# A change to a kernel

A Trainium2 kernel in raw Bass for eight cores. Each change is traced through the code before it is run; then its result is given, and at the end why.

## The inputs

From the reference program:

~~~python
kernel_name = 'mk_hybrid_d1_jaxref_1024_b73a17'
~~~

The reference program's inputs, by name, type and shape, before any split over the cores:

~~~text
L0_attn_a_inputs: float32 [8, 2048, 1024]
L0_attn_a_W_qkv: float32 [1024, 3072]
L0_attn_a_W_out: float32 [1024, 1024]
L0_attn_b_Wq: float32 [1024, 1024]
L0_attn_b_Wk: float32 [1024, 1024]
L0_attn_b_Wv: float32 [1024, 1024]
L0_attn_b_Wo: float32 [1024, 1024]
L0_attn_b_lq1: float32 [64]
L0_attn_b_lk1: float32 [64]
L0_attn_b_lq2: float32 [64]
L0_attn_b_lk2: float32 [64]
L0_attn_b_ln_g: float32 [128]
L0_attn_b_ln_b: float32 [128]
L0_ffn_w1: float32 [4096, 1024]
L0_ffn_conv_w: float32 [4096, 1, 3]
L0_ffn_conv_b: float32 [4096]
L0_ffn_w2: float32 [1024, 4096]
~~~

## The kernel

This version passes the check below. Parts that the changes do not touch are left out, as marked.

~~~python
import numpy as np
import ml_dtypes
from contextlib import ExitStack
import concourse.bass as bass
import concourse.mybir as mybir
from concourse.bass_utils import run_bass_kernel_spmd
F32 = mybir.dt.float32
BF16 = mybir.dt.bfloat16
FP8 = mybir.dt.float8e4
OP = mybir.AluOpType
AF = mybir.ActivationFunctionType
AX = mybir.AxisListType
NCORES = 8
NTOK = 2048
D = 1024
TT = NTOK // 128
DC = D // 128
DH = 4096
HC = DH // 128
TCH = 256
NTC = NTOK // TCH
NI = TCH // 128
LN_EPS = 1e-5
MAGIC = 12582912.0
LAM_INIT = float(0.8 - 0.6 * np.exp(-0.3 * 12))
ENGS = ("sync", "vector", "scalar", "tensor", "gpsimd")
def free_ap(t, off, dims):
    return bass.AP(t, off, [[t.ap().ap[0][0], 128]] + dims)
def rows_ap(t, rows, dims):
    return bass.AP(t, 0, [[t.ap().ap[0][0], rows]] + dims)
def barrier(eng, me, S, k):
    if me != "sync":
        eng.drain()
    eng.sem_inc(S["bar_" + me], 1)
    for o in ENGS:
        eng.wait_ge(S["bar_" + o], k)
PRING = 8
class Plan:
    def __init__(self, which):
        self.causal = which == "a"
        self.sizes = (4, 8, 12, 16) if self.causal else (16, 16, 16, 16)
        self.starts = [sum(self.sizes[:k]) for k in range(4)]
        self.hp = sum(self.sizes)
        self.steps = DC * self.hp
        self.pitch = 4 if self.causal else 6
        self.gw = 65 if self.causal else 129
        self.vst = 16 * 65 if self.causal else 8 * 129
        self.epi = (6, 14, 26, 42) if self.causal else (18, 34, 50, 66)
        self.otr = (8, 16, 28, 44) if self.causal else (28, 40, 56, 74)
        self.nrm, self.btr, self.bbc = (34, 35, 36) if self.causal else (49, 51, 53)
        self.small = 1 if self.causal else 0
        self.pv = {}
        for c in range(DC):
            for s0, nk in zip(self.starts, self.sizes):
                d = {4: 2, 8: 3}.get(nk, 4)
                for i in range(nk):
                    p = c * self.hp + s0 + 2 + d + i * (nk - d) // nk
                    self.pv.setdefault(p, []).append(c * self.hp + s0 + i)
    def step(self, n):
        c, o = divmod(n, self.hp)
        gr = max(k for k in range(4) if self.starts[k] <= o)
        i = o - self.starts[gr]
        if not self.causal:
            return c, gr, i, i, 0
        return (c, gr, i, 4 * gr + i, i) if i < 4 else (c, gr, i, i - 4, 0)
    def proj_at(self, p):
        c, o = divmod(p, self.hp)
        k, part = divmod(o, self.pitch)
        return (c + 1, k, part) if c < DC - 1 and k < 8 and part < 4 else None
    def group_at(self, p, table):
        for gr, o in enumerate(table):
            c, rest = divmod(p - o, self.hp)
            if rest == 0 and 0 <= c < DC:
                return 4 * c + gr
        return None
    def acc(self, h, qt):
        if self.causal:
            return h, qt * 65
        return (4 * h + qt) // 3, (4 * h + qt) % 3 * 129
    def wcasts(self, c):
        return 8 + 2 * (c + 1) if c < 2 else 16 + 2 * (c + 1)
def attn_sp(s, g, S, which, src, dst):
    P = Plan(which)
    dr, XIN, WST = g["dr"], g["AXIN"], g["WST"]
    xs, xd = dr[src].tensor, dr[dst].tensor
    wv, ww = (dr["wqkv"], 3 * D) if P.causal else (dr["wv"], D)
    wq, wk = (dr["wqkv"], dr["wqkv"]) if P.causal else (dr["wq"], dr["wk"])
    wo = dr["wouta"] if P.causal else dr["wo"]
    n_w = 0
    def xload(n):
        s.dma_start(XIN[:, (n % 4) * D:(n % 4 + 1) * D],
                    bass.AP(xs, (n % TT) * 128 * D, [[D, 128], [1, D]])
                    ).then_inc(S["ldx%d" % (n % 4)], 16)
    def wload(ap):
        nonlocal n_w
        if n_w >= 2:
            s.wait_ge(S["wcast"], n_w - 1)
        s.dma_start(WST[:, (n_w % 2) * D:(n_w % 2 + 1) * D], ap
                    ).then_inc(S["ldw%d" % (n_w % 2)], 16)
        n_w += 1
    def qk(c):
        for wt, woff in ((wq, 0), (wk, D if P.causal else 0)):
            wload(bass.AP(wt.tensor, woff + c * 128, [[ww, 128], [128 * ww, DC], [1, 128]]))
    for j in range(TT):
        if j >= 4:
            s.wait_ge(S["xn"], j - 3)
        xload(j)
        if j == 3:
            for d in range(DC):
                wload(bass.AP(wv.tensor, d * 128 * ww + (2 * D if P.causal else 0),
                              [[ww, 128], [1, D]]))
        if j == 5:
            qk(0)
        if j == 8:
            qk(1)
    for d in range(DC):
        wload(bass.AP(wo.tensor, d * 128 * D, [[D, 128], [1, D]]))
    for c in range(2, DC):
        qk(c)
    s.wait_ge(S["xn"], TT)
    for j in range(4):
        xload(TT + j)
    for j in range(TT):
        s.wait_ge(S["oadd"], j + 1)
        s.dma_start(bass.AP(xd, j * 128 * D, [[D, 128], [1, D]]),
                    XIN[:, (j % 4) * D:(j % 4 + 1) * D]).then_inc(S["stx%d" % (j % 4)], 16)
        if 2 <= j and j + 2 < TT:
            s.wait_ge(S["stx%d" % ((j - 2) % 4)], 16 * ((j - 2) // 4 + 1))
            xload(TT + j + 2)
    for k in range(4):
        s.wait_ge(S["stx%d" % k], 16 * (TT // 4))
def attn_pe(t, g, S, which):
    P = Plan(which)
    XLNT, VB, OPR, WV, WQK, QT, KT, PR, SQ, CID, CIDF = (
        g[n] for n in ("XLNT", "VB", "OPR", "WV", "WQK", "QT", "KT", "PR", "SQ", "CID", "CIDF"))
    SC = (g["s0"], g["s1"])
    OB = [g[n] for n in (("o0a", "o1a") if P.causal else ("o0b", "o1b", "o2b"))]
    MB = (g["m0" + which], g["m1" + which])
    used = [0, 0]
    def take(b):
        if used[b]:
            t.wait_ge(S["mev%d" % b], used[b])
        used[b] += 1
    def xtr(j):
        t.wait_ge(S["xn"], j + 1)
        if j >= 2:
            t.wait_ge(S["xcol"], j - 1)
        for d in range(DC):
            i = t.transpose(g["xt%d" % (j % 2)][:, d * 128:(d + 1) * 128],
                            g["XB"][:, (j % 2) * D + d * 128:(j % 2) * D + (d + 1) * 128], CID[:])
        i.then_inc(S["xtr"], 1)
    def vproj(j):
# ... lines 153 to 155 left out
        for half in range(2):
            for d in range(DC):
                if j == 0 and half == 0:
                    t.wait_ge(S["wcast"], d + 1)
                i = t.matmul(SC[j % 2][:, half * 512:(half + 1) * 512],
                             XLNT[:, d * NTOK + j * 128:d * NTOK + (j + 1) * 128],
                             WV[:, d * D + half * 512:d * D + (half + 1) * 512],
                             start=(d == 0), stop=(d == DC - 1))
        i.then_inc(S["vproj"], 1)
    def proj(c, k, part):
        tc, w0 = k // 2, (c % 2) * 2 * D + (k % 2) * D
        if part == 0:
            t.wait_ge(S["wcast"], P.wcasts(c))
            take(0)
        for d in (2 * part, 2 * part + 1):
            i = t.matmul(MB[0][:, 0:512], WQK[:, w0 + d * 128:w0 + (d + 1) * 128],
                         XLNT[:, d * NTOK + tc * 512:d * NTOK + (tc + 1) * 512],
                         start=(d == 0), stop=(d == DC - 1))
        if part == 3:
            i.then_inc(S["proj"], 1)
    def norms(c):
        t.wait_ge(S["sq"], 8 * (c + 1))
        take(P.small)
        for k in range(8):
            for q in range(4):
                n = (k % 2) * 16 + k // 2 * 4 + q
                i = t.matmul(MB[P.small][:, 2 * n:2 * n + 2],
                             SQ[:, k * 512 + q * 128:k * 512 + (q + 1) * 128],
                             g["CHALF"][:], start=True, stop=True)
        i.then_inc(S["nrm"], 1)
    def bound_rows(c):
        t.wait_ge(S["nmax"], c + 1)
        take(P.small)
        for k in range(2):
            i = t.transpose(MB[P.small][0:2, k * 128:(k + 1) * 128],
                            g["LC"][:, 16 + 2 * k:18 + 2 * k], CIDF[:])
        i.then_inc(S["btr"], 1)
    def bound_all(c):
        t.wait_ge(S["bdiag"], c + 1)
        take(P.small)
        t.matmul(MB[P.small][:, 0:2], g["ONES"][0:2, :], g["LC"][0:2, 24:26],
                 start=True, stop=True).then_inc(S["bbc"], 1)
    def scores(n):
        c, gr, i, kt, r = P.step(n)
        if n >= 2:
            t.wait_ge(S["exp"], n - 1)
        else:
            t.wait_ge(S["vev"], TT)
        sc, b = SC[n % 2], (c % 2) * NTOK
        for h in range(2):
            mm = t.matmul(sc[:, h * 512 + r * 128:(h + 1) * 512],
                          KT[h * 64:(h + 1) * 64, b + kt * 128:b + (kt + 1) * 128],
                          QT[h * 64:(h + 1) * 64, b + gr * 512 + r * 128:b + (gr + 1) * 512],
                          start=True, stop=True, tile_position=(h * 64, 0))
        mm.then_inc(S["score"], 1)
    def pv(n):
        c, gr, i, kt, r = P.step(n)
        if i == 0:
            if 4 * c + gr:
                t.wait_ge(S["ofree"], 4 * c + gr)
            else:
                t.wait_ge(S["xcol"], TT)
        t.wait_ge(S["exp"], n + 1)
        if P.causal and i < 4:
            t.wait_ge(S["mask"], (4 * c + gr) * 4 + i + 1)
        seen = set()
        for h in range(2):
            for qt in range(r, 4):
                bank, col = P.acc(h, qt)
                v0 = kt * P.vst + ((2 * c + h) if P.causal else c) * P.gw
                mm = t.matmul(OB[bank][:, col:col + P.gw],
                              PR[:, (n % PRING) * 1024 + h * 512 + qt * 128:
                                 (n % PRING) * 1024 + h * 512 + (qt + 1) * 128],
                              VB[:, v0:v0 + P.gw],
                              start=(i == 0 and bank not in seen), stop=False,
                              skip_group_check=True)
                seen.add(bank)
        mm.then_inc(S["pv"], 1)
    def otr(G):
        t.wait_ge(S["onorm"], G + 1)
        take(P.small)
        for qt in range(4):
            i = t.transpose(g["mt"][:, qt * 128:(qt + 1) * 128],
                            g["NB"][:, qt * 128:(qt + 1) * 128], CID[:])
        i.then_inc(S["otr"], 1)
    if not P.causal:
        t.wait_ge(S["lam"], 1)
        take(0)
        t.matmul(MB[0][:, 0:1], g["CONESF"][0:1, :], g["SR2"][0:1, 133:134],
                 start=True, stop=True).then_inc(S["lambc"], 1)
    xtr(0)
    xtr(1)
    for j in range(TT):
        vproj(j)
        if j + 2 < TT:
            xtr(j + 2)
        if j % 4 == 3:
            for k in (j // 2 - 1, j // 2):
                for part in range(4):
                    proj(0, k, part)
    norms(0)
    bound_rows(0)
    bound_all(0)
    for p in range(P.steps + 12):
        if p < P.steps:
            scores(p)
        for n in P.pv.get(p, ()):
            pv(n)
        pj = P.proj_at(p)
        if pj:
            proj(*pj)
        c, o = divmod(p, P.hp)
        if c < DC - 1:
            if o == P.nrm:
                norms(c + 1)
            if o == P.btr:
                bound_rows(c + 1)
            if o == P.bbc:
                bound_all(c + 1)
        G = P.group_at(p, P.otr)
        if G is not None:
            otr(G)
    t.wait_ge(S["wcast"], 3 * DC + 8)
    t.wait_ge(S["exp"], P.steps)
    for j in range(TT):
        t.wait_ge(S["epi"], 4 * (DC - 1) + j // 4 + 1)
        if j >= 2:
            t.wait_ge(S["oadd"], j - 1)
        for half in range(2):
            for c in range(DC):
                i = t.matmul(SC[j % 2][:, half * 512:(half + 1) * 512],
                             OPR[:, c * NTOK + j * 128:c * NTOK + (j + 1) * 128],
                             WV[:, c * D + half * 512:c * D + (half + 1) * 512],
                             start=(c == 0), stop=(c == DC - 1))
        i.then_inc(S["oproj"], 1)
def attn_act(s, g, S, which):
    P = Plan(which)
    VB, PR, LC = g["VB"], g["PR"], g["LC"]
    SC = (g["s0"], g["s1"])
    def xln(j):
        s.wait_ge(S["xrs"], j + 1)
        if j >= 2:
            s.wait_ge(S["xtr"], j - 1)
        s.activation(g["XB"][:, (j % 2) * D:(j % 2 + 1) * D],
                     g["AXIN"][:, (j % 4) * D:(j % 4 + 1) * D], AF.Identity,
                     scale=g["RS"][:, j % 2:j % 2 + 1],
                     bias=g["RS"][:, 2 + j % 2:3 + j % 2]).then_inc(S["xn"], 1)
    def vev(j):
        s.wait_ge(S["vproj"], j + 1)
        s.activation(free_ap(VB, j * P.vst + 1, [[P.gw, 1024 // (P.gw - 1)], [1, P.gw - 1]]),
                     SC[j % 2][:], AF.Copy).then_inc(S["vev"], 1)
# ... lines 307 to 316 left out
    for n in range(P.steps):
        c, gr, i, kt, r = P.step(n)
        if n % P.hp == 0:
            s.wait_ge(S["bias"], c + 1)
        s.wait_ge(S["score"], n + 1)
        if n >= PRING:
            s.wait_ge(S["pv"], n - PRING + 1)
        w = [[512, 2], [1, 512 - r * 128]]
        s.activation(free_ap(PR, (n % PRING) * 1024 + r * 128, w),
                     free_ap(SC[n % 2], r * 128, w), AF.Exp, scale=0.125,
                     bias=LC[:, 28 + c % 2:29 + c % 2]).then_inc(S["exp"], 1)
def attn_pool(p_, g, S, which):
    P = Plan(which)
    WST, WV, WQK, LC, RS, SQ = (g[n] for n in ("WST", "WV", "WQK", "LC", "RS", "SQ"))
    n_w = n_ln = 0
    def cast(dst):
        nonlocal n_w
        p_.wait_ge(S["ldw%d" % (n_w % 2)], 16 * (n_w // 2 + 1))
        p_.tensor_copy(dst, WST[:, (n_w % 2) * D:(n_w % 2 + 1) * D]).then_inc(S["wcast"], 1)
        n_w += 1
    def qk(c):
        if c >= 2:
            p_.wait_ge(S["proj"], 8 * (c - 1))
        for k in range(2):
            w0 = (c % 2) * 2 * D + k * D
            cast(WQK[:, w0:w0 + D])
    def xrs(j):
        p_.wait_ge(S["xvar"], j + 1)
        if j >= 2:
            p_.wait_ge(S["xn"], j - 1)
        b = j % 2
        p_.tensor_tensor(RS[:, b:b + 1], RS[:, 4 + b:5 + b], RS[:, 8:9], OP.pow
                         ).then_inc(S["xpow"], 1)
        p_.wait_ge(S["xpow"], j + 1)
        p_.tensor_tensor(RS[:, 2 + b:3 + b], RS[:, 6 + b:7 + b], RS[:, b:b + 1], OP.mult
                         ).then_inc(S["xrs"], 1)
    def squares(c, k):
        p_.wait_ge(S["pjev"], 8 * c + k + 1)
        if c:
            p_.wait_ge(S["nrm"], c)
        src = g["QT" if k % 2 == 0 else "KT"]
        o = (c % 2) * NTOK + k // 2 * 512
        p_.tensor_tensor(SQ[:, k * 512:(k + 1) * 512], src[:, o:o + 512], src[:, o:o + 512],
                         OP.mult).then_inc(S["sq"], 1)
    def bias(c):
        p_.wait_ge(S["bmax"], c + 1)
        p_.tensor_tensor(LC[:, 27:28], LC[:, 26:27], RS[:, 9:10], OP.pow).then_inc(S["bpow"], 1)
        p_.wait_ge(S["bpow"], c + 1)
        p_.tensor_scalar(LC[:, 28 + c % 2:29 + c % 2], LC[:, 27:28], -0.125, None, OP.mult
                         ).then_inc(S["bias"], 1)
    def headln(G):
        p_.wait_ge(S["ovar"], G + 1)
        p_.tensor_tensor(LC[:, 40:44], LC[:, 36:40], free_ap(RS, 8, [[0, 4], [1, 1]]), OP.pow
                         ).then_inc(S["opow"], 1)
        p_.wait_ge(S["opow"], G + 1)
        p_.tensor_tensor(LC[:, 44:48], free_ap(LC, 32, [[1, 4]]), LC[:, 40:44], OP.mult
                         ).then_inc(S["ors"], 1)
    for j in range(TT):
        xrs(j)
        if j == 2:
            for d in range(DC):
                cast(WV[:, d * D:(d + 1) * D])
        if j == 5:
            qk(0)
        if j == 8:
            qk(1)
    for k in range(8):
        squares(0, k)
    bias(0)
    for p in range(P.steps + 12):
        pj = P.proj_at(p)
        c, o = divmod(p, P.hp)
        if pj and pj[2] == 3:
            squares(pj[0], pj[1])
        if c == 0 and o % P.pitch == 0 and o // P.pitch < DC:
            d = o // P.pitch
            if d == 0:
                p_.wait_ge(S["vproj"], TT)
            cast(WV[:, d * D:(d + 1) * D])
        if c + 2 < DC and o == 7 * P.pitch + 4:
            qk(c + 2)
        if c < DC - 1 and o == P.bbc + 1:
            bias(c + 1)
        if not P.causal:
            G = P.group_at(p, [e + 2 for e in P.epi])
            if G is not None:
                headln(G)
def attn_dve(v, g, S, which):
    P = Plan(which)
    XLNT, VB, OPR, QT, KT, PR, LC, RS, XIN, F = (
        g[n] for n in ("XLNT", "VB", "OPR", "QT", "KT", "PR", "LC", "RS", "AXIN", "FSC"))
    SC = (g["s0"], g["s1"])
    OB = [g[n] for n in (("o0a", "o1a") if P.causal else ("o0b", "o1b", "o2b"))]
    MB = (g["m0" + which], g["m1" + which])
    U, NB = g["AU"], g["NB"]
    def xstat(j):
# ... lines 413 to 425 left out
    def xcol(j):
        v.wait_ge(S["xtr"], j + 1)
        v.tensor_copy(free_ap(XLNT, j * 128, [[NTOK, DC], [1, 128]]),
                      free_ap(g["xt%d" % (j % 2)], 0, [[128, DC], [1, 128]])
                      ).then_inc(S["xcol"], 1)
    def pjev(c, k):
        v.wait_ge(S["proj"], 8 * c + k + 1)
        dst = QT if k % 2 == 0 else KT
        o = (c % 2) * NTOK + k // 2 * 512
        v.tensor_copy(dst[:, o:o + 512], MB[0][:, 0:512])
        v.drain().then_inc(S["pjev"], 1)
        v.sem_inc(S["mev0"], 1)
    def nmax(c):
        v.wait_ge(S["nrm"], c + 1)
        v.tensor_reduce(LC[:, 16:20], free_ap(MB[P.small], 0, [[32, 2], [1, 2], [2, 16]]),
                        AX.X, OP.max)
        v.drain().then_inc(S["nmax"], 1)
        v.sem_inc(S["mev%d" % P.small], 1)
    def bdiag(c):
        v.wait_ge(S["btr"], c + 1)
        v.tensor_reduce(LC[0:2, 20:22], rows_ap(MB[P.small], 2, [[128, 2], [1, 128]]), AX.X, OP.max)
        v.drain()
        v.tensor_tensor(LC[0:2, 22:23], LC[0:2, 20:21], LC[0:2, 21:22], OP.mult)
        v.drain()
        v.tensor_scalar(LC[0:2, 24:26], g["CIDF"][0:2, 0:2], LC[0:2, 22:23], None, OP.mult)
        v.drain().then_inc(S["bdiag"], 1)
        v.sem_inc(S["mev%d" % P.small], 1)
    def bmax(c):
        v.wait_ge(S["bbc"], c + 1)
        v.tensor_reduce(LC[:, 26:27], MB[P.small][:, 0:2], AX.X, OP.max)
        v.drain().then_inc(S["bmax"], 1)
        v.sem_inc(S["mev%d" % P.small], 1)
    def mask(n):
        c, gr, i, kt, r = P.step(n)
        if i >= 4:
            return
        v.wait_ge(S["exp"], n + 1)
        w = free_ap(PR, (n % PRING) * 1024 + r * 128, [[512, 2], [1, 128]])
        v.tensor_tensor(w, w, free_ap(g["TRI"], 0, [[0, 2], [1, 128]]), OP.mult
                        ).then_inc(S["mask"], 1)
    def sums_a(G):
        v.wait_ge(S["pv"], (G // 4) * P.hp + P.starts[G % 4] + P.sizes[G % 4])
        for h in range(2):
            v.reciprocal(LC[:, 4 * h:4 * h + 4], free_ap(OB[h], 0, [[65, 4], [1, 1]]))
        v.drain()
        if G:
            v.wait_ge(S["otr"], G)
        for h in range(2):
            v.tensor_tensor(free_ap(NB, h * 64, [[128, 4], [1, 64]]),
                            free_ap(OB[h], 1, [[65, 4], [1, 64]]),
                            free_ap(LC, 4 * h, [[1, 4], [0, 64]]), OP.mult)
        v.drain().then_inc(S["onorm"], 1)
        v.sem_inc(S["ofree"], 1)
    def sums_b(G):
        v.wait_ge(S["pv"], 16 * (G + 1))
        v.reciprocal(LC[:, 0:3], free_ap(OB[0], 0, [[129, 3], [1, 1]]))
        v.reciprocal(LC[:, 3:6], free_ap(OB[1], 0, [[129, 3], [1, 1]]))
        v.reciprocal(LC[:, 6:8], free_ap(OB[2], 0, [[129, 2], [1, 1]]))
        v.drain()
        v.tensor_scalar(LC[:, 8:12], LC[:, 4:8], g["LAMN"][:, 0:1], None, OP.mult)
        v.tensor_tensor(free_ap(U, 0, [[128, 3], [1, 128]]),
                        free_ap(OB[0], 1, [[129, 3], [1, 128]]),
                        free_ap(LC, 0, [[1, 3], [0, 128]]), OP.mult)
        v.tensor_scalar(U[:, 384:512], OB[1][:, 1:129], LC[:, 3:4], None, OP.mult)
        v.drain()
        for qt in range(4):
            bank, col = P.acc(1, qt)
            u = U[:, qt * 128:(qt + 1) * 128]
            v.scalar_tensor_tensor(u, OB[bank][:, col + 1:col + 129], LC[:, 8 + qt:9 + qt], u,
                                   OP.mult, OP.add)
        v.drain().then_inc(S["ofree"], 1)
    def stats_b(G):
        for qt in range(4):
            v.bn_stats(F[:, 14 + 6 * qt:20 + 6 * qt], U[:, qt * 128:(qt + 1) * 128])
        v.drain()
        for qt in range(4):
            v.bn_aggr(F[:, 38 + 2 * qt:40 + 2 * qt], F[:, 14 + 6 * qt:20 + 6 * qt])
        v.drain()
        v.tensor_scalar(LC[:, 32:36], free_ap(F, 38, [[2, 4], [1, 1]]), -1.0, None, OP.mult)
        v.tensor_scalar(LC[:, 36:40], free_ap(F, 39, [[2, 4], [1, 1]]), LN_EPS, None, OP.add)
        v.drain().then_inc(S["ovar"], 1)
    def norm_b(G):
        v.wait_ge(S["ors"], G + 1)
        if G:
            v.wait_ge(S["otr"], G)
        for qt in range(4):
            v.tensor_scalar(NB[:, qt * 128:(qt + 1) * 128], U[:, qt * 128:(qt + 1) * 128],
                            LC[:, 40 + qt:41 + qt], LC[:, 44 + qt:45 + qt], OP.mult, OP.add)
        v.drain().then_inc(S["onorm"], 1)
    def epi(G):
        v.wait_ge(S["otr"], G + 1)
        c, gr = divmod(G, 4)
        dst = OPR[:, c * NTOK + gr * 512:c * NTOK + (gr + 1) * 512]
        if P.causal:
            v.tensor_copy(dst, g["mt"][:, 0:512])
        else:
            v.tensor_scalar(dst, g["mt"][:, 0:512], g["LNC"][:, 0:1], g["LNC"][:, 1:2],
                            OP.mult, OP.add)
        v.drain().then_inc(S["epi"], 1)
        v.sem_inc(S["mev%d" % P.small], 1)
    xstat(0)
    xstat(1)
# ... lines 528 to 546 left out
    for j in range(TT):
        if j + 3 < TT:
            xstat(j + 3)
        if j + 1 < TT:
            xcol(j + 1)
        if j % 4 == 3:
            for k in (j // 2 - 1, j // 2):
                pjev(0, k)
    nmax(0)
    bdiag(0)
    bmax(0)
    for p in range(P.steps + 12):
        c, o = divmod(p, P.hp)
        if P.causal and 1 <= p <= P.steps:
            mask(p - 1)
        pj = P.proj_at(p)
        if pj and pj[2] == 3:
            pjev(pj[0], pj[1])
        if c < DC - 1 and o == P.nrm:
            nmax(c + 1)
        G = P.group_at(p, P.epi)
        if G is not None:
            if P.causal:
                sums_a(G)
            else:
                sums_b(G)
        if not P.causal:
            G = P.group_at(p, [e + 1 for e in P.epi])
            if G is not None:
                stats_b(G)
        if c < DC - 1 and o == P.btr:
            bdiag(c + 1)
        if not P.causal:
            G = P.group_at(p, [e + 3 for e in P.epi])
            if G is not None:
                norm_b(G)
        if c < DC - 1 and o == P.bbc:
            bmax(c + 1)
        G = P.group_at(p, P.otr)
        if G is not None:
            epi(G)
    for j in range(TT):
        v.wait_ge(S["oproj"], j + 1)
        v.wait_ge(S["ldx%d" % (j % 4)], 16 * ((TT + j) // 4 + 1))
        x = XIN[:, (j % 4) * D:(j % 4 + 1) * D]
        v.tensor_tensor(x, SC[j % 2][:], x, OP.add).then_inc(S["oadd"], 1)
NABS = 16
WCOL = DH * D // 128 // NABS
def weight_tiles():
    out = []
    for wi in range(2):
        rows, cols = (DH, D) if wi == 0 else (D, DH)
        for r in range(rows // 128):
            for s_ in range(cols // 1024):
                out.append((wi, r * 128 * cols + s_ * 1024, cols, r, s_))
    return out
def wprep_sp(s, g, S):
# ... lines 604 to 619 left out
def wprep_act(s, g, S):
    WIN, WB = g["WIN"], g["WB"]
# ... lines 622 to 626 left out
    for n in range(len(weight_tiles())):
# ... lines 628 to 630 left out
        s.activation(WB[:, (n % 2) * 1024:(n % 2 + 1) * 1024],
                     WIN[:, (n % 8) * 1024:(n % 8 + 1) * 1024], AF.Copy,
                     bias=-MAGIC).then_inc(S["wtern"], 1)
def wprep_dve(v, g, S):
    WIN, ACC, SR2, PERS, PSS = (g[n] for n in ("WIN", "ACC", "SR2", "PERS", "w_s"))
    for n in range(0, 2 * NABS, 2):
        v.wait_ge(S["ldabs%d" % (n % 4)], 16 * (n // 4 + 1))
        v.tensor_reduce(ACC[:, n:n + 1], WIN[:, (n % 4) * WCOL:(n % 4 + 1) * WCOL],
                        AX.X, OP.add, apply_absolute_value=True).then_inc(S["wabs_v"], 1)
    v.wait_ge(S["wabs_s"], NABS)
    v.drain()
# ... lines 642 to 658 left out
    tiles = weight_tiles()
    for n in range(len(tiles) + 2):
        if n < len(tiles):
# ... lines 662 to 665 left out
            v.drain()
            v.tensor_scalar(w, w, -1.0, MAGIC, OP.max, OP.add).then_inc(S["wround"], 1)
        k = n - 2
        if k >= 0:
# ... lines 670 to 675 left out
            v.tensor_copy(dst, free_ap(g["w_t%d" % (k % 4)], 0, [[128, 8], [1, 128]]),
                          saturate=False).then_inc(S["wev"], 1)
def wprep_pe(t, g, S):
    PSS, SR2 = g["w_s"], g["SR2"]
    t.wait_ge(S["wacc"], 1)
    t.matmul(PSS[0:1, 0:2], g["CONESCOL"][:], g["ACC"][:, 32:34],
             start=True, stop=True).then_inc(S["wsum"], 1)
    t.wait_ge(S["wscale"], 1)
    t.matmul(PSS[:, 8:12], g["CONESF"][0:1, :], SR2[0:1, 2:6],
             start=True, stop=True).then_inc(S["wbc"], 1)
    for n in range(len(weight_tiles())):
        t.wait_ge(S["wtern"], n + 1)
# ... lines 688 to 694 left out
LAG = 10
RING = 48
QRING = 16
NS = NTC * HC
XW = TCH + 2
POS = NS + HC + LAG
def prelude_at(s):
    j = 2 * (s // 32) + 3 + (s % 32) // 16
    return j if s < NS and j < TT else None
# ... lines 704 to 706 left out
    def xin(j):
        if j >= 2:
            s.wait_ge(S["xn"], j - 1)
        s.dma_start(X[:, (j % 2) * D:(j % 2 + 1) * D],
                    bass.AP(xs, j * 128 * D, [[D, 128], [1, D]])).then_inc(S["ldx%d" % (j % 2)], 16)
# ... lines 712 to 752 left out
def ffn_pe(t, g, S, reload):
    W1T, W2T, XQT, HQ = g["W1T"], g["W2T"], g["XQT"], g["HQ"]
    def xtr(j):
        t.wait_ge(S["xq"], j + 1)
        if j:
            t.wait_ge(S["xcol"], j)
        for c in range(DC):
            i = t.transpose(g["f_t"][:, c * 128:(c + 1) * 128],
                            g["XQ"][:, (j % 2) * D + c * 128:(j % 2) * D + (c + 1) * 128],
                            g["CID"][:])
        i.then_inc(S["xtr"], 1)
    def first(n):
        i, ch = n // HC, n % HC
        if ch == 0:
            t.wait_ge(S["xcol"], min(TT, 2 * i + 3))
            t.wait_ge(S["xpad"], 2 if i == NTC - 1 else 1)
        if reload and i == 0 and ch % 8 == 0:
# ... lines 770 to 773 left out
        for d in range(DC):
            mm = t.matmul(g["f_h%d" % (n % 2)][:, 0:XW],
                          W1T[:, d * DH + ch * 128:d * DH + (ch + 1) * 128],
                          XQT[:, x0 + d * XW:x0 + (d + 1) * XW],
                          start=(d == 0), stop=(d == DC - 1))
        mm.then_inc(S["h"], 1)
    def second(m):
        i, ch = m // HC, m % HC
# ... lines 782 to 793 left out
        if ch == HC - 1:
            mm.then_inc(S["y"], 1)
        elif m % 4 == 3:
            mm.then_inc(S["hqfree"], 1)
    xtr(0)
    xtr(1)
    xtr(2)
    for p in range(POS):
# ... lines 802 to 812 left out
        if 0 <= i < NTC and p % HC == 3:
            t.wait_ge(S["hmax"], i + 1)
            for k in range(NI):
                mm = t.transpose(g["f_s"][:, k * 128:(k + 1) * 128],
                                 g["AM"][:, k * 128:(k + 1) * 128], g["CIDF"][:])
            mm.then_inc(S["hmaxt"], 1)
        if 0 <= i < NTC and p % HC == 5:
            t.wait_ge(S["hdiag"], i + 1)
            mm = t.matmul(g["f_s"][:, 256:512], g["ONES"][:], g["DG"][:],
                          start=True, stop=True)
            mm.then_inc(S["hbc"], 1)
def ffn_act(s, g, S):
    XIN, XN, XQT, HS = g["XIN"], g["XN"], g["XQT"], g["HS"]
    CW, CB = g["CONVP"], g["CONVB"]
    def xln(j):
        s.wait_ge(S["xrs"], j + 1)
        if j >= 2:
            s.wait_ge(S["xq"], j - 1)
        s.activation(XN[:, (j % 2) * D:(j % 2 + 1) * D], XIN[:, (j % 2) * D:(j % 2 + 1) * D],
                     AF.Identity, scale=g["RS"][:, j % 2:j % 2 + 1],
                     bias=g["RS"][:, 2 + j % 2:3 + j % 2]).then_inc(S["xn"], 1)
    def xev(j):
        i = j // 2
# ... lines 836 to 853 left out
    for p in range(NS + HC):
        if p < NS:
            s.wait_ge(S["h"], p + 1)
            s.activation(g["T0"][:, (p % 2) * TCH:(p % 2 + 1) * TCH],
                         g["f_h%d" % (p % 2)][:, 0:TCH], AF.Identity,
                         scale=CW[:, (p % HC) * 3:(p % HC) * 3 + 1],
                         bias=CB[:, p % HC:p % HC + 1]).then_inc(S["tap0"], 1)
        n = p - 1
        if 0 <= n < NS:
# ... lines 863 to 868 left out
            if n % 4 == 3:
                G = n // 4
# ... lines 871 to 887 left out
def ffn_pool(p_, g, S):
    HS, RS = g["HS"], g["RS"]
    p_.memset(free_ap(g["XQT"], 0, [[XW, DC], [1, 1]]), 0.0).then_inc(S["xpad"], 1)
    def xrs(j):
        p_.wait_ge(S["xvar"], j + 1)
        if j >= 2:
            p_.wait_ge(S["xn"], j - 1)
        b = j % 2
        p_.tensor_tensor(RS[:, b:b + 1], RS[:, 4 + b:5 + b], RS[:, 8:9], OP.pow
                         ).then_inc(S["xpow"], 1)
        p_.wait_ge(S["xpow"], j + 1)
        p_.tensor_tensor(RS[:, 2 + b:3 + b], RS[:, 6 + b:7 + b], RS[:, b:b + 1], OP.mult
                         ).then_inc(S["xrs"], 1)
    for j in range(3):
        xrs(j)
    for p in range(POS):
# ... lines 904 to 910 left out
        G = (p - HC - LAG + 3) // 4
# ... lines 912 to 920 left out
def ffn_dve(v, g, S):
    XIN, XN, HS, HQ, F, RS = (g[n] for n in ("XIN", "XN", "HS", "HQ", "FSC", "RS"))
    CW, AM, U, T0 = g["CONVP"], g["AM"], g["U"], g["T0"]
# ... lines 924 to 936 left out
    def xscale(j):
        b = j % 2
        v.wait_ge(S["xn"], j + 1)
        v.tensor_reduce(F[:, 16:17], XN[:, b * D:(b + 1) * D], AX.X, OP.max,
                        apply_absolute_value=True)
        v.drain()
        v.tensor_scalar(F[:, 18 + b:19 + b], F[:, 16:17], 1e-5, 1.0 / 127, OP.max, OP.mult)
        v.drain()
        v.reciprocal(F[:, 20 + b:21 + b], F[:, 18 + b:19 + b])
        v.drain()
    def xround(j):
        b = j % 2
        if j >= 2:
            v.wait_ge(S["xtr"], j - 1)
        x = XN[:, b * D:(b + 1) * D]
        v.tensor_scalar(x, x, F[:, 20 + b:21 + b], MAGIC, OP.mult, OP.add)
        v.drain()
        v.tensor_scalar(g["XQ"][:, b * D:(b + 1) * D], x, MAGIC, F[:, 18 + b:19 + b],
                        OP.subtract, OP.mult).then_inc(S["xq"], 1)
# ... lines 956 to 960 left out
    for p in range(POS + 1):
# ... lines 962 to 985 left out
        if p % 4 == 1 and p > 1 and (p - 5) // 4 < NS // 4:
            G = (p - 5) // 4
# ... lines 988 to 1015 left out
        G = (p - HC - LAG + 2) // 4
        if p >= HC + LAG - 2 and (p - HC - LAG + 2) % 4 == 0 and G < NS // 4:
            v.wait_ge(S["hm"], G + 1)
            if G >= 4:
                done = G - 3
                v.wait_ge(S["hqfree"], done - done // 8)
                if done // 8:
                    v.wait_ge(S["y"], done // 8)
            h0, q0 = (4 * G % RING) * TCH, (4 * G % QRING) * TCH
            v.tensor_scalar(HQ[:, q0:q0 + 1024], HS[:, h0:h0 + 1024], MAGIC, MAGIC,
# ... lines 1026 to 1033 left out
ATTN_SEMS = ["ldx0", "ldx1", "ldx2", "ldx3", "ldw0", "ldw1", "stx0", "stx1", "stx2", "stx3",
# ... lines 1035 to 1038 left out
FFN_SEMS = ["ldx0", "ldx1", "ldw1_0", "ldw1_1", "ldw1_2", "ldw1_3", "ldw2_0", "ldw2_1",
# ... lines 1040 to 1043 left out
WPREP_SEMS = ["ldabs0", "ldabs1", "ldabs2", "ldabs3", "ldw0", "ldw1", "ldw2", "ldw3", "ldw4",
              "ldw5", "ldw6", "ldw7", "wabs_v", "wabs_s", "wacc", "wsum", "wscale", "wbc",
              "wround", "wtern", "wtr", "wev"]
def build_nc():
    nc = bass.Bass("TRN2", target_bir_lowering=False)
    dr = {}
    def din(name, shape, dt=F32):
        dr[name] = nc.dram_tensor(name, shape, dt, kind="ExternalInput").ap()
# ... lines 1052 to 1063 left out
    dr["out"] = nc.dram_tensor("out", [NTOK, D], F32, kind="ExternalOutput").ap()
    for nm in ("xa", "xb", "xc"):
        dr[nm] = nc.dram_tensor(nm, [NTOK, D], F32, kind="Internal").ap()
    dr["w1q"] = nc.dram_tensor("w1q", [128, DC * DH], FP8, kind="Internal").ap()
    dr["w2q"] = nc.dram_tensor("w2q", [128, HC * D], FP8, kind="Internal").ap()
    with ExitStack() as stack:
        E = stack.enter_context
        def sems(prefix, names):
            return {n: E(nc.semaphore(prefix + n)) for n in names}
        SB_ = sems("", ["bar_" + e for e in ENGS])
# ... lines 1074 to 1077 left out
        def sb(st, name, cols, dt=F32, rows=128):
            g[name] = st.enter_context(nc.sbuf_tensor(name, [rows, cols], dt))
        sb(stack, "CID", 128, BF16); sb(stack, "CIDF", 128)
# ... lines 1081 to 1086 left out
        def ps(st, name, cols, dt=F32):
            g[name] = st.enter_context(nc.psum_tensor(name, [128, cols], dt))
        def ffn_tiles():
            with ExitStack() as st:
# ... lines 1091 to 1101 left out
                sb(st, "T0", 2 * TCH); sb(st, "U", 2 * TCH); sb(st, "SB", 2 * TCH)
                sb(st, "DG", TCH)
                for k in range(2):
                    ps(st, "f_h%d" % k, 512)
                for k in range(4):
                    ps(st, "f_y%d" % k, 512)
                ps(st, "f_t", 1024, BF16); ps(st, "f_s", 512)
        def attn_tiles():
            with ExitStack() as st:
                sb(st, "XLNT", DC * NTOK, BF16); sb(st, "VB", 16 * 1040, BF16)
                sb(st, "OPR", DC * NTOK, BF16)
                sb(st, "QT", 2 * NTOK, BF16); sb(st, "KT", 2 * NTOK, BF16)
                sb(st, "PR", PRING * 1024, BF16); sb(st, "SQ", 8 * 512, BF16)
                sb(st, "WV", DC * D, BF16); sb(st, "WQK", 4 * D, BF16); sb(st, "WST", 2 * D)
                sb(st, "AXIN", 4 * D); sb(st, "XB", 2 * D, BF16)
                sb(st, "AU", 512); sb(st, "NB", 512, BF16); sb(st, "LC", 48)
                ps(st, "s0", 1024); ps(st, "s1", 1024)
                for names, dt in ((("o0a", "o1a", "m0a", "m1a"), F32),
                                  (("o0b", "o1b", "o2b", "m0b"), F32),
                                  (("xt0", "xt1", "xt2", "mt"), BF16)):
                    with ExitStack() as pst:
                        for nm in names:
                            ps(pst, nm, 512 if dt == F32 else 1024, dt)
                g["m1b"] = g["m0b"]
        attn_tiles()
        ffn_tiles()
        consts = (("cid", "CID"), ("cidf", "CIDF"), ("chalf", "CHALF"),
                  ("conesf", "CONESF"), ("conescol", "CONESCOL"), ("lqk", "LQK"),
                  ("convw", "CONVP"), ("convb", "CONVB"))
        n_in = 16 * (len(consts) + 3)
        with nc.Block() as block:
            @block.sync
# ... lines 1134 to 1177 left out
            def _(s):
                barrier(s, "scalar", SB_, 1)
                attn_act(s, g, SA, "a")
                barrier(s, "scalar", SB_, 2)
                wprep_act(s, g, SW)
                barrier(s, "scalar", SB_, 3)
                ffn_act(s, g, SF1)
                barrier(s, "scalar", SB_, 4)
                attn_act(s, g, SA, "b")
                barrier(s, "scalar", SB_, 5)
                ffn_act(s, g, SF2)
                barrier(s, "scalar", SB_, 6)
            @block.tensor
            def _(t):
                barrier(t, "tensor", SB_, 1)
                attn_pe(t, g, SA, "a")
                barrier(t, "tensor", SB_, 2)
                wprep_pe(t, g, SW)
                barrier(t, "tensor", SB_, 3)
                ffn_pe(t, g, SF1, False)
                barrier(t, "tensor", SB_, 4)
                attn_pe(t, g, SA, "b")
                barrier(t, "tensor", SB_, 5)
                ffn_pe(t, g, SF2, True)
                barrier(t, "tensor", SB_, 6)
            @block.gpsimd
            def _(p):
                barrier(p, "gpsimd", SB_, 1)
                attn_pool(p, g, SA, "a")
                barrier(p, "gpsimd", SB_, 2)
                barrier(p, "gpsimd", SB_, 3)
                ffn_pool(p, g, SF1)
                barrier(p, "gpsimd", SB_, 4)
                attn_pool(p, g, SA, "b")
                barrier(p, "gpsimd", SB_, 5)
                ffn_pool(p, g, SF2)
                barrier(p, "gpsimd", SB_, 6)
    return nc
_CACHED = {}
def _constants():
    cid = np.eye(128, dtype=ml_dtypes.bfloat16)
    cidf = np.eye(128, dtype=np.float32)
    cmask = np.zeros((128, 896), dtype=ml_dtypes.bfloat16)
    for i in range(128):
        cmask[i, 384 + i:896] = 1.0
    chalf = np.zeros((128, 2), dtype=ml_dtypes.bfloat16)
    chalf[0:64, 0] = 1.0
    chalf[64:128, 1] = 1.0
    conesf = np.ones((1, 128), dtype=np.float32)
    conescol = np.ones((128, 1), dtype=np.float32)
    return cid, cidf, cmask, chalf, conesf, conescol
# ... lines 1229 to 1259 left out
~~~

## The check

Each version is built for the chip and then run in the instruction-level simulator with its race detector on. The run must end, and the outputs must be finite and agree with the reference within bounds. A version can fail by a data race, a semaphore race, a deadlock, NaN or inf, wrong values, a read of memory that it has not written, or a refusal by the build. The simulator fills memory that was never written with NaN and refuses most reads of bytes that still belong to an earlier tile.

## Change 1, to the kernel above

~~~diff
--- before.py
+++ after.py
@@ -42,20 +42,14 @@
         self.starts = [sum(self.sizes[:k]) for k in range(4)]
         self.hp = sum(self.sizes)
         self.steps = DC * self.hp
-        self.pitch = 4 if self.causal else 6
         self.gw = 65 if self.causal else 129
         self.vst = 16 * 65 if self.causal else 8 * 129
-        self.epi = (6, 14, 26, 42) if self.causal else (18, 34, 50, 66)
-        self.otr = (8, 16, 28, 44) if self.causal else (28, 40, 56, 74)
-        self.nrm, self.btr, self.bbc = (34, 35, 36) if self.causal else (49, 51, 53)
         self.small = 1 if self.causal else 0
-        self.pv = {}
-        for c in range(DC):
-            for s0, nk in zip(self.starts, self.sizes):
-                d = {4: 2, 8: 3}.get(nk, 4)
-                for i in range(nk):
-                    p = c * self.hp + s0 + 2 + d + i * (nk - d) // nk
-                    self.pv.setdefault(p, []).append(c * self.hp + s0 + i)
+        self.pe = [[] for _ in range(self.steps + 40)]
+        self.dve, self.pool = [], []
+        self.place()
+        self.dve.sort()
+        self.pool.sort()
     def step(self, n):
         c, o = divmod(n, self.hp)
         gr = max(k for k in range(4) if self.starts[k] <= o)
@@ -63,22 +57,120 @@
         if not self.causal:
             return c, gr, i, i, 0
         return (c, gr, i, 4 * gr + i, i) if i < 4 else (c, gr, i, i - 4, 0)
-    def proj_at(self, p):
-        c, o = divmod(p, self.hp)
-        k, part = divmod(o, self.pitch)
-        return (c + 1, k, part) if c < DC - 1 and k < 8 and part < 4 else None
-    def group_at(self, p, table):
-        for gr, o in enumerate(table):
-            c, rest = divmod(p - o, self.hp)
-            if rest == 0 and 0 <= c < DC:
-                return 4 * c + gr
-        return None
     def acc(self, h, qt):
         if self.causal:
             return h, qt * 65
         return (4 * h + qt) // 3, (4 * h + qt) % 3 * 129
     def wcasts(self, c):
         return 8 + 2 * (c + 1) if c < 2 else 16 + 2 * (c + 1)
+    def place(self):
+        t, done = 0, []
+        bank = [0, 0]
+        n_pv, opened, last = 0, 0, {}
+        tiles = nrm = btr = bbc = None
+        otr = []
+        for p in range(self.steps + 40):
+            if p >= self.steps and n_pv == self.steps and not otr:
+                break
+            c, o = divmod(p, self.hp)
+            if p < self.steps:
+                r = self.step(p)[4]
+                if p >= 2:
+                    t = max(t, done[p - 2])
+                t += 110 + (4 - r) * 56
+                done.append(max(t + 100, done[-1] if done else 0) + 260 + (4 - r) * 214)
+                if o == 0 and c < DC - 1:
+                    tiles, nrm = [(c + 1, k, d) for k in range(8) for d in range(8)], None
+            end = done[p] - 480 if p < self.steps else t + 1000
+            while True:
+                ready = False
+                if n_pv < min(p - 1, self.steps):
+                    cc, gr, i, kt, r = self.step(n_pv)
+                    mask = 500 if self.causal and i < 4 else 0
+                    ready = t >= done[n_pv] + 100 + mask and t >= opened
+                    cost = 2 * (4 - r) * 56
+                    must = n_pv <= p - 6
+                    if must or (ready and t + cost <= end):
+                        t = max(t, done[n_pv] + 100 + mask, opened) + cost
+                        self.pe[p].append(("pv", n_pv))
+                        n_pv += 1
+                        if i == self.sizes[gr] - 1:
+                            G = 4 * cc + gr
+                            if self.causal:
+                                self.dve.append((t, "sums", G))
+                                opened = t + 1700
+                                otr.append((t + 2600, G))
+                            else:
+                                self.dve += [(t, "sums", G), (t + 3200, "stats", G),
+                                             (t + 8000, "norm", G)]
+                                self.pool.append((t + 5800, "headln", G))
+                                opened = t + 3300
+                                otr.append((t + 10000, G))
+                        continue
+                if otr and t >= otr[0][0] and t >= bank[self.small] and (t + 330 <= end) and not (
+                        self.small == 0 and tiles and tiles[0][2]):
+                    G = otr.pop(0)[1]
+                    t += 330
+                    self.pe[p].append(("otr", G))
+                    self.dve.append((t, "epi", G))
+                    bank[self.small] = t + 1300
+                    continue
+                late = tiles and 64 - len(tiles) < 64 * (o + 1) // (self.hp - 10)
+                if tiles and (late or t + 265 <= end) and (tiles[0][2] or t >= bank[0]):
+                    cn, k, d = tiles.pop(0)
+                    t += 265
+                    self.pe[p].append(("mm", cn, k, d))
+                    if d == 7:
+                        self.dve.append((t, "pjev", cn, k))
+                        self.pool.append((t + 800, "sq", cn, k))
+                        bank[0] = t + 1300
+                        if k == 7:
+                            nrm = (t + 2600, cn)
+                    continue
+                b = self.small
+                if nrm and t >= nrm[0] and t >= bank[b]:
+                    t += 2000
+                    self.pe[p].append(("nrm", nrm[1]))
+                    self.dve.append((t, "nmax", nrm[1]))
+                    btr, nrm, bank[b] = (t + 1300, nrm[1]), None, t + 1300
+                    continue
+                if btr and t >= btr[0] and t >= bank[b]:
+                    t += 200
+                    self.pe[p].append(("btr", btr[1]))
+                    self.dve.append((t, "bdiag", btr[1]))
+                    bbc, btr, bank[b] = (t + 1500, btr[1]), None, t + 1500
+                    continue
+                if bbc and t >= bbc[0] and t >= bank[b]:
+                    t += 150
+                    self.pe[p].append(("bbc", bbc[1]))
+                    self.dve.append((t, "bmax", bbc[1]))
+                    self.pool.append((t + 700, "bias", bbc[1]))
+                    bbc, bank[b] = None, t + 1300
+                    continue
+                if p < self.steps and o == self.hp - 1 and (tiles or nrm or btr or bbc):
+                    waits = [x[0] for x in (nrm, btr, bbc) if x] + [bank[0], bank[b]]
+                    t = end = max([t + 300] + waits) + 300
+                    end += 2000
+                    continue
+                if p >= self.steps:
+                    if n_pv < self.steps:
+                        t = max(t, opened, done[n_pv] + 700)
+                    elif otr:
+                        t = max(t, otr[0][0], bank[self.small])
+                    end = t + 1000
+                    if n_pv == self.steps and not otr:
+                        break
+                    if n_pv < self.steps and n_pv >= p - 1:
+                        break
+                    continue
+                break
+            if self.causal and p < self.steps and self.step(p)[2] < 4:
+                self.dve.append((done[p], "mask", p))
+            if p < self.steps:
+                if c == 0 and o % 4 == 1 and o // 4 < DC:
+                    self.pool.append((t, "wo", o // 4))
+                if o == 34 and c + 2 < DC:
+                    self.pool.append((t, "qk", c + 2))
 def attn_sp(s, g, S, which, src, dst):
     P = Plan(which)
     dr, XIN, WST = g["dr"], g["AXIN"], g["WST"]
@@ -162,16 +254,15 @@
                              WV[:, d * D + half * 512:d * D + (half + 1) * 512],
                              start=(d == 0), stop=(d == DC - 1))
         i.then_inc(S["vproj"], 1)
-    def proj(c, k, part):
+    def proj(c, k, d):
         tc, w0 = k // 2, (c % 2) * 2 * D + (k % 2) * D
-        if part == 0:
+        if d == 0:
             t.wait_ge(S["wcast"], P.wcasts(c))
             take(0)
-        for d in (2 * part, 2 * part + 1):
-            i = t.matmul(MB[0][:, 0:512], WQK[:, w0 + d * 128:w0 + (d + 1) * 128],
-                         XLNT[:, d * NTOK + tc * 512:d * NTOK + (tc + 1) * 512],
-                         start=(d == 0), stop=(d == DC - 1))
-        if part == 3:
+        i = t.matmul(MB[0][:, 0:512], WQK[:, w0 + d * 128:w0 + (d + 1) * 128],
+                     XLNT[:, d * NTOK + tc * 512:d * NTOK + (tc + 1) * 512],
+                     start=(d == 0), stop=(d == DC - 1))
+        if d == DC - 1:
             i.then_inc(S["proj"], 1)
     def norms(c):
         t.wait_ge(S["sq"], 8 * (c + 1))
@@ -251,30 +342,27 @@
             xtr(j + 2)
         if j % 4 == 3:
             for k in (j // 2 - 1, j // 2):
-                for part in range(4):
-                    proj(0, k, part)
+                for d in range(DC):
+                    proj(0, k, d)
     norms(0)
     bound_rows(0)
     bound_all(0)
-    for p in range(P.steps + 12):
+    for p in range(len(P.pe)):
         if p < P.steps:
             scores(p)
-        for n in P.pv.get(p, ()):
-            pv(n)
-        pj = P.proj_at(p)
-        if pj:
-            proj(*pj)
-        c, o = divmod(p, P.hp)
-        if c < DC - 1:
-            if o == P.nrm:
-                norms(c + 1)
-            if o == P.btr:
-                bound_rows(c + 1)
-            if o == P.bbc:
-                bound_all(c + 1)
-        G = P.group_at(p, P.otr)
-        if G is not None:
-            otr(G)
+        for kind, *w in P.pe[p]:
+            if kind == "pv":
+                pv(*w)
+            elif kind == "mm":
+                proj(*w)
+            elif kind == "otr":
+                otr(*w)
+            elif kind == "nrm":
+                norms(*w)
+            elif kind == "btr":
+                bound_rows(*w)
+            else:
+                bound_all(*w)
     t.wait_ge(S["wcast"], 3 * DC + 8)
     t.wait_ge(S["exp"], P.steps)
     for j in range(TT):
@@ -383,24 +471,19 @@
     for k in range(8):
         squares(0, k)
     bias(0)
-    for p in range(P.steps + 12):
-        pj = P.proj_at(p)
-        c, o = divmod(p, P.hp)
-        if pj and pj[2] == 3:
-            squares(pj[0], pj[1])
-        if c == 0 and o % P.pitch == 0 and o // P.pitch < DC:
-            d = o // P.pitch
-            if d == 0:
+    for _, kind, *w in P.pool:
+        if kind == "sq":
+            squares(*w)
+        elif kind == "headln":
+            headln(*w)
+        elif kind == "bias":
+            bias(*w)
+        elif kind == "qk":
+            qk(*w)
+        else:
+            if w[0] == 0:
                 p_.wait_ge(S["vproj"], TT)
-            cast(WV[:, d * D:(d + 1) * D])
-        if c + 2 < DC and o == 7 * P.pitch + 4:
-            qk(c + 2)
-        if c < DC - 1 and o == P.bbc + 1:
-            bias(c + 1)
-        if not P.causal:
-            G = P.group_at(p, [e + 2 for e in P.epi])
-            if G is not None:
-                headln(G)
+            cast(WV[:, w[0] * D:(w[0] + 1) * D])
 def attn_dve(v, g, S, which):
     P = Plan(which)
     XLNT, VB, OPR, QT, KT, PR, LC, RS, XIN, F = (
@@ -456,9 +539,7 @@
         v.drain().then_inc(S["bmax"], 1)
         v.sem_inc(S["mev%d" % P.small], 1)
     def mask(n):
-        c, gr, i, kt, r = P.step(n)
-        if i >= 4:
-            return
+        r = P.step(n)[4]
         v.wait_ge(S["exp"], n + 1)
         w = free_ap(PR, (n % PRING) * 1024 + r * 128, [[512, 2], [1, 128]])
         v.tensor_tensor(w, w, free_ap(g["TRI"], 0, [[0, 2], [1, 128]]), OP.mult
@@ -555,36 +636,28 @@
     nmax(0)
     bdiag(0)
     bmax(0)
-    for p in range(P.steps + 12):
-        c, o = divmod(p, P.hp)
-        if P.causal and 1 <= p <= P.steps:
-            mask(p - 1)
-        pj = P.proj_at(p)
-        if pj and pj[2] == 3:
-            pjev(pj[0], pj[1])
-        if c < DC - 1 and o == P.nrm:
-            nmax(c + 1)
-        G = P.group_at(p, P.epi)
-        if G is not None:
+    for _, kind, *w in P.dve:
+        if kind == "mask":
+            mask(*w)
+        elif kind == "pjev":
+            pjev(*w)
+        elif kind == "sums":
             if P.causal:
-                sums_a(G)
+                sums_a(*w)
             else:
-                sums_b(G)
-        if not P.causal:
-            G = P.group_at(p, [e + 1 for e in P.epi])
-            if G is not None:
-                stats_b(G)
-        if c < DC - 1 and o == P.btr:
-            bdiag(c + 1)
-        if not P.causal:
-            G = P.group_at(p, [e + 3 for e in P.epi])
-            if G is not None:
-                norm_b(G)
-        if c < DC - 1 and o == P.bbc:
-            bmax(c + 1)
-        G = P.group_at(p, P.otr)
-        if G is not None:
-            epi(G)
+                sums_b(*w)
+        elif kind == "stats":
+            stats_b(*w)
+        elif kind == "norm":
+            norm_b(*w)
+        elif kind == "epi":
+            epi(*w)
+        elif kind == "nmax":
+            nmax(*w)
+        elif kind == "bdiag":
+            bdiag(*w)
+        else:
+            bmax(*w)
     for j in range(TT):
         v.wait_ge(S["oproj"], j + 1)
         v.wait_ge(S["ldx%d" % (j % 4)], 16 * ((TT + j) // 4 + 1))
~~~

### Trace

1. The diff, in order.
- `Plan.__init__`: `pitch`, `epi`, `otr`, `nrm/btr/bbc` and the `pv` dictionary go. `pe`, `dve` and `pool` lists arrive, filled by `place()`, with `dve` and `pool` sorted.
- `proj_at` and `group_at` go. `place()` models time in ns with `t`, `done`, `bank`, `opened` and `otr`.
- `attn_pe`: `proj` takes one `d` per call (PSUM `m0`, semaphores `proj`, `mev0`), and its main loop plays `P.pe[p]`.
- `attn_pool`: plays `P.pool` (`sq`, `headln`, `bias`, `qk`, `wo`).
- `attn_dve`: `mask` loses its early return, and the loop plays `P.dve`. No buffer or semaphore is new.

2. Does the split `proj` keep its accumulation? `start=(d == 0)`, `stop=(d == DC - 1)`, eight calls on one bank, with `take(0)` at `d == 0`. Scores and pv go to other banks. With causal `small=1`, norms use `m1a`. In the b pass, the test `self.small == 0 and tiles and tiles[0][2]` keeps otr from entering mid-tile, and `nrm` is set only after the last tile. The Trainium skill's PSUM page confines the `first_mm` clear to its own bank and quadrants, so the groups stay separate. Closed.

3. Do PE and DVE agree on the evacuation order of one bank? `pjev`, `nmax`, `bdiag`, `bmax` and `epi` are stamped with the PE's `t` after the instruction; `t` grows, so sorting preserves PE order and the `mev` counts match. `mask` is appended only for `self.step(p)[2] < 4`, so its lost guard is replaced. Closed.

4. Which waits cross between groups in the causal pass? `pv` with `i == 0` waits `S["ofree"], 4 * c + gr`. `sums_a(G)` runs `if G: v.wait_ge(S["otr"], G)` before its `ofree` increment. The required PE order is therefore otr(G-1) before the first pv of group G+1. Does `place()` enforce it? It models only `opened = t + 1700`; pv is tried first, and otr needs `t + 330 <= end`. Nothing states the dependency, so the plan must be run.

5. Head 0, a pass (exp adds 260+214(4-r); end = done-480).
- p0: t=334, done 1550, three tiles, t=1129. p1: done 2452, t=1937. p2: pv0, done 3140, t=3137. p3: done 3877, t=3568, bank0=4868.
- p4: pv1, pv2, t=4462. p5: pv3 ends G0 at 4852; opened 6552, otr(0) due 7452. p6: seven late tiles, t=7195. p7: t=7626. p8: pv4, t=8408; otr(0) needs 8738 > 8696.
- p9: pv5-7, t=9414, end 9812: otr(0) fits, t=9744. pv12, the first of G2, is later. Good.
- pv11 at p13 ends G1 at 15996; otr(1) due 18596. At p17, t=20649, end 21049: otr(1) is placed, before pv24.

6. Rest of head 0.
- p25: pv23 ends G2 at 31684, otr(2) due 34284. p28: pv24, six late tiles, t=35596. p29: pv25-27, last two tiles, t=37132, nrm due 39732. p30: pv28, otr(2) needs 38244 > 38202.
- p31: otr(2) at 39026. p33: nrm, t=42590. p35: btr. p37: bbc, t=46188.
- p38: pv36, done 48604. p39: pv37, t=48270, done 49720. Nothing is pending, so the end-of-head force branch is not taken.

7. Head 1 begins with n_pv=38. Times below are relative to 48604, so done38=0, done39=1116.
- p40 (r=0): t=334, done 2232, end 1752; pv38 to 782, three tiles, t=1577.
- p41 (r=1): t=1855, done 3134, end 2654; pv39 ends G3 at 2303; opened 4003, otr(3) due 4903. Two tiles, t=2833.
- p42 (r=2): t=3055, done 3822; two tiles, t=3585.
- p43 (r=3): t=3751, done 4325, end 3845; the late eighth tile, t=4016, bank0=5316; pv40 does not fit.
- p44 (r=0): t=4350, done 5566, end 5086; pv40 to 4798; pv41 needs 5134.
- p45 (r=1): t=5076, done 6468, end 5988; pv41 5412, pv42 5636, pv43 5748. G4 ends: sums(4) at 5748, opened 7448. otr(3) is due, but 5748+330=6078 > 5988. Five late tiles (8 to 13, threshold 12.8), t=7073.
- p46 (r=2): t=7295, done 8083, end 7603. pv44 is not opened. otr(3): 7625 > 7603, refused. Two late tiles, t=7825.
- p47 (r=3): t=7991, done 8565, end 8085: pv44 needs 8439, otr(3) 8321; both refused. One tile, t=8256.
- p48 (r=0): t=8590, done 9806, end 9326. pv44 is ready (opened 7448, done44+600=6166) and ends at 9038, within end. It is tried before otr and is placed.

8. Real waits for that order. pv(44) is c=1, gr=1, i=0, so the PE waits `ofree >= 5`. Only sums(0) to sums(3) can have supplied four. sums_a(4) waits `otr >= 4`; the PE has issued otr(0), otr(1), otr(2), and otr(3) lies behind pv(44) in the same stream. The TensorE reorder the skill describes only pulls weight loads ahead; it says matmuls stay in program order. `otr` is incremented nowhere else. PE waits on DVE and DVE on PE for ever.

9. Could an earlier stop or another release intervene? The first pv of G4, pv40, needs `ofree >= 4` from sums_a(3), which needs `otr >= 3`; otr(2) at p31 precedes it. The `must` rule at p48 is 44 <= 42, false, so pv44 went in by readiness, not force. The wait cycle follows from program order alone, whatever the real durations.

10. Remaining places. The pool `wo` casts wait for `vproj` TT once and follow the old order. `sq` and `qk` are stamped after their PE producers and change nothing about the cycle. The omitted parts (`vproj` opening, `xstat`, wprep, ffn) lie outside it.

11. Weighing: accumulation and bank order close, but the plan places pv(44) ahead of otr(3) while sums_a(4) sits between them. This is certain on every schedule, in the first attention pass. The forecast is a deadlock.

Verdict before the run: it deadlocks (chance of passing: 4 in 100).

### Result

The version deadlocked.

~~~text
DeadlockException: Deadlock detected!
simulate(): machine quiescent with 5 timeline(s) still parked — deadlock:
  Core 0: DVE waits for PE, PE waits for DVE.
  Core 0: DVE is stuck at I-1207 (EventSemaphore, just before kernel.py:555): a_otr (Sem144) is 3 and must be >= 4. PE I-15935 (Matmult, kernel.py:329) would add 1, but comes 37 instructions after I-15898, where PE is stuck; 60 more instructions would add to it.
  Core 0: PE is stuck at I-15898 (EventSemaphore, just before kernel.py:317): a_ofree (Sem142) is 4 and must be >= 5. DVE I-1211 (EventSemaphore, just before kernel.py:545) would add 1, but comes 4 instructions after I-1207, where DVE is stuck; 59 more instructions would add to it.
  Core 0: SP is stuck at I-138 (EventSemaphore, just before kernel.py:190): a_wcast (Sem122) is 22 and must be >= 23. PL I-36366 (TensorCopy, kernel.py:423) would add 1, but comes 23 instructions after I-36343, where PL is stuck; 41 more instructions would add to it.
  Core 0: PL is stuck at I-36343 (EventSemaphore, just before kernel.py:447): a_pjev (Sem126) is 17 and must be >= 18. DVE I-1218 (Drain, just before kernel.py:545) would add 1, but comes 11 instructions after I-1207, where DVE is stuck; 110 more instructions would add to it.
  Core 0: ACT is stuck at I-9119 (EventSemaphore, just before kernel.py:413): a_score (Sem138) is 49 and must be >= 50. PE I-15911 (Matmult, kernel.py:297) would add 1, but comes 13 instructions after I-15898, where PE is stuck; 782 more instructions would add to it.
~~~

## Trying a fix

Step 8 found this fault: DVE at `a_otr` 3 of 4 is `sums_a(4)`, PE at `a_ofree` 4 of 5 is `pv(44)`, and `otr(3)` lies 37 instructions behind it. The planner must place `otr(G-1)` before the last `pv` of group G, because later `pjev` items also queue behind `sums_a(G)`.

~~~diff
--- before.py
+++ after.py
@@ -92,4 +92,10 @@
                     must = n_pv <= p - 6
                     if must or (ready and t + cost <= end):
+                        if self.causal and otr and i == self.sizes[gr] - 1:
+                            t = max(t, otr[0][0], bank[self.small]) + 330
+                            G = otr.pop(0)[1]
+                            self.pe[p].append(("otr", G))
+                            self.dve.append((t, "epi", G))
+                            bank[self.small] = t + 1300
                         t = max(t, done[n_pv] + 100 + mask, opened) + cost
                         self.pe[p].append(("pv", n_pv))
~~~

In the causal pass every `sums_a(G)` now follows `otr(G-1)` in the plan, so neither `ofree` nor `mev0` can close the cycle. The forced `otr` uses bank `m1a`, apart from open projection tiles. In the b pass `norm_b(G)` has the same `otr` wait, but the 16-step groups leave several steps of room at tile boundaries. That estimate, and a race or deadlock hidden by the first stop, are the remaining risks. Chance of passing: 77 in 100.

The patched version passed the check.

The run confirms that placing `otr(G-1)` ahead removes the stop in the causal pass and that no later fault fails the check; the patched version was not run on a chip. The patch cures the fault. "The planner must place" is too strong: a second `NB` half would also break this cycle, and `otr(G-1)` may follow the last `pv` of group G as long as no PE wait before it needs an increment from behind `sums_a(G)`. It gives up issuing a ready last `pv` before a pending `otr`. `norm_b` has the same wait, and `place()` still guards it only by modelled times.

## Why change 1 failed

The deciding rule comes from the code and the message: each queue waits for an increment that lies behind the other queue's wait, and no timing can supply either. Before the change the fixed tables protected these lines: `otr(3)` stood at position 44 and pv(44) at 49. A chip would hang too: the skill has VectorE strict FIFO and matmuls in program order.

The trace in hindsight. The trace's forecast was right; steps 4, 7 and 8 decided it. Steps 5 to 7 treat the floored `64 * (o + 1) // (self.hp - 10)` too generously.

Step 5: "three tiles, t=1129" is two, 864; p2's t=3137 is 2872, so p3's "done 3877" is 3614; "seven late tiles, t=7195" is six, 6930; "ends G1 at 15996" is 14936, so otr(1) is due at 17536; p17 has t=19232 and end 19770 before otr(1).

Step 6: "ends G2 at 31684" is 31327; "six late tiles, t=35596" is five, 34974; "last two tiles" is three; "done 48604" is 48247. Every other absolute time in that step is 357 too high.

Step 7: p41's "Two tiles, t=2833" is one, 2568; p42 runs from 2790 to 3320, not 3055 to 3585; p43 starts at 3486 with done 4296, end 3816 and two tiles; "Five late tiles (8 to 13, threshold 12.8), t=7073" is four, threshold 12, 6808; p47's "One tile" is two. The other times of p46 and p47 before 8256 are 265 too high; otr(3) is still refused at both, by 7360 > 7338 and 8056 > 7820.

The times rejoin at 8256 before p48, and every `pv` and `otr` that steps 5 to 7 place stands at its named position; only tile counts and times change.

To carry over. When a timing model replaces fixed issue tables, list each wait that links two engines' streams and check the generated order against it; a delay estimate such as `opened` does not carry a dependency such as `otr` before the next `ofree`.
